# A change to a kernel

A Trainium2 kernel in raw Bass. Each change is traced through the code before it is run; then its result is given, and at the end why.

## The inputs

The reference program's inputs, by name, type and shape:

~~~text
x: float32 [3125, 128]
src: int32 [100000]
dst: int32 [100000]
edge_weight: float32 [100000]
L0_gnn_W1: float32 [3, 128, 128]
L0_gnn_b1: float32 [3, 128]
L0_gnn_W2: float32 [3, 128, 128]
L0_gnn_b2: float32 [3, 128]
L0_gnn_gamma: float32 [3, 128]
L0_gnn_beta: float32 [3, 128]
L1_gnn_W_in: float32 [128, 32]
L1_gnn_b_in: float32 [32]
L1_gnn_Wl0: float32 [32, 128]
L1_gnn_bl0: float32 [128]
L1_gnn_Wr0: float32 [32, 128]
L1_gnn_br0: float32 [128]
L1_gnn_att0: float32 [4, 32]
L1_gnn_bo0: float32 [128]
L1_gnn_g0: float32 [128]
L1_gnn_be0: float32 [128]
L1_gnn_Wl1: float32 [128, 128]
L1_gnn_bl1: float32 [128]
L1_gnn_Wr1: float32 [128, 128]
L1_gnn_br1: float32 [128]
L1_gnn_att1: float32 [4, 32]
L1_gnn_bo1: float32 [128]
L1_gnn_g1: float32 [128]
L1_gnn_be1: float32 [128]
L1_gnn_Wl2: float32 [128, 128]
L1_gnn_bl2: float32 [128]
L1_gnn_Wr2: float32 [128, 128]
L1_gnn_br2: float32 [128]
L1_gnn_att2: float32 [4, 32]
L1_gnn_bo2: float32 [128]
L1_gnn_g2: float32 [128]
L1_gnn_be2: float32 [128]
L1_gnn_W_out: float32 [128, 128]
L1_gnn_b_out: float32 [128]
L2_gnn_hyperedge_weight: float32 [625]
L2_gnn_W: float32 [128, 128]
L2_gnn_b: float32 [128]
L3_gnn_mW1: float32 [257, 128]
L3_gnn_mb1: float32 [128]
L3_gnn_mW2: float32 [128, 128]
L3_gnn_mb2: float32 [128]
L3_gnn_uW1: float32 [256, 128]
L3_gnn_ub1: float32 [128]
L3_gnn_ln_g: float32 [128]
L3_gnn_ln_b: float32 [128]
L3_gnn_uW2: float32 [128, 128]
L3_gnn_ub2: float32 [128]
~~~

## The kernel

This version passes the check below. Parts that the changes do not touch are left out, as marked.

~~~python
from contextlib import ExitStack
from itertools import count
import concourse.bass as bass
from concourse import mybir
F32 = mybir.dt.float32
BF16 = mybir.dt.bfloat16
F16 = mybir.dt.float16
I32 = mybir.dt.int32
ALU = mybir.AluOpType
ACT = mybir.ActivationFunctionType
AX_X = mybir.AxisListType.X
N = 3125
E = 100000
# ... lines 14 to 16 left out
P = 125
WIN = N // P
TILES = E // P
RROWS = 100
TPR = TILES // RROWS
HALF = 4
QUADS = TILES // HALF
RING = 20
STAGES = RING // HALF
HELD = 18
TEAMS = QUADS + WIN - 1
BLOCKS = 14
BSTEPS = TEAMS // BLOCKS
BT = BSTEPS * HALF
SIDE_BLOCKS = BLOCKS // 2
GROUP = BSTEPS // 4
# ... lines 33 to 35 left out
STEPS = TEAMS * HALF
PAIR = 2 * HALF
LOOPS = TEAMS // 2
AHEAD = 4
PAD = STEPS + AHEAD * HALF
ACCW = D + 2 * HEADS + 1
ROW = D + HEADS
# ... lines 43 to 53 stand in the diff
FIELDS = 6
COLS = FIELDS * SIDE
UNIT = 16
FIVE = 5
assert QUADS % RING == 0 and RING % HALF == 0 and TILES % HALF == 0
assert TEAMS == BLOCKS * BSTEPS and BSTEPS % AHEAD == 0 and GROUP * AHEAD == BSTEPS and BT <= 128
assert TEAMS % AHEAD == 0 and COLS >= N and UNIT ** FIELDS <= 2 ** 24 and WIN % FIVE == 0
assert STEPS % PAIR == 0 and WIN * P == N and TILES * P == E
# ... lines 62 to 90 left out
    def sb(self, name, shape, dt=F32):
        return self.ctx.enter_context(self.nc.sbuf_tensor(f"{name}_{self.stage}", shape, dt))
# ... lines 93 to 101 left out
PIECES = ((0, 112), (112, P))
# ... lines 103 to 196 left out
def normalize(nc, y, eps, before=None, gain=None, shift=None, func=None, after=None, store=None):
# ... lines 198 to 250 left out
def normalize_to_features(nc, g, y, gain, shift, func, dst, onto=False):
    with Scope(nc) as sc:
# ... lines 253 to 256 left out
        grown = sc.sb("grown", [D, N]) if onto else dst
# ... lines 258 to 309 left out
def before(i, unit=1):
# ... lines 311 to 318 left out
def gather_rows(pool, i, p, table, rows, raw, now, key, shift, held_up, freed, fetched, staged, rows_in):
# ... lines 320 to 323 left out
    pool.tensor_scalar(now[:, p, :], raw[:, p, :], float(shift), 0.0, ALU.add, ALU.max).then_inc(staged[p], 1)
# ... lines 325 to 352 left out
def neighbour_sums(nc, g, table, y):
    width = D + 1
    with Scope(nc) as sc:
# ... lines 356 to 370 left out
        def _(pool):
            with pool.If(many_pairs(pool, g)):
                prime(pool, fetched, staged)
                pool.wait_ge(tabled, 16)
                with pool.Fori(0, LOOPS) as i:
                    for p in range(2):
                        gather_rows(pool, i, p, table, rows, raw, now, g.src_key, N // 2, held_up, [summed], fetched, staged, rows_in)
        @block.vector
        def _(dve):
            with dve.If(many_pairs(dve, g)):
# ... lines 381 to 386 left out
                with dve.Fori(0, LOOPS) as i:
# ... lines 388 to 391 left out
        def _(pe):
            with pe.If(many_pairs(pe, g)):
                prime(pe, summed)
                pe.wait_ge(ones_set, 1)
                with pe.Fori(0, LOOPS) as i:
# ... lines 397 to 401 left out
def after(k, lag=0):
    return k - lag + 1 + AHEAD
def by_engine(q, picks):
    return picks and q % PICK == PICK - 1
def gather_quads(pool, table, rows, now, held_up, staged, kept, rows_in, picks=False):
    with pool.Fori(0, QUADS // RING) as i:
        for q in range(RING):
# ... lines 409 to 411 left out
            hold(pool, kept, RING * i + q + 1, held_up)
# ... lines 413 to 415 left out
def pass_quads(sp, g, now, staged, rows_in, here, kept, step_done, held, fetch=None, fetched=(), fetching=None):
    def stage(n, group):
        sp.dma_start(now[:, n, :], g.tile_src[:, bass.ds(HALF * HALF * group, HALF * HALF)]).then_inc(staged[n], 16)
    def free(quad):
        last = sp.value_load(g.quad_done[0:1, bass.ds(quad, 1)], min_val=1 + AHEAD, max_val=TEAMS + AHEAD)
        sp.wait_ge(step_done, last)
        sp.sem_inc(kept, 1)
    def quads(i):
        for q in range(RING):
            if q >= held or not isinstance(i, int):
                free(RING * i + q - held)
            if fetch is not None and q % PICK == PICK - 3:
                fetch(i, q + 2)
            if by_engine(q, fetch is not None):
                hold(sp, rows_in[q], landed(i, HALF - 1), fetching)
                sp.wait_ge(fetched[q // PICK], landed(i, len(PIECES)))
# ... lines 432 to 436 left out
    sp.sem_inc(kept, RING)
# ... lines 438 to 440 left out
    with sp.Fori(1, QUADS // RING) as i:
        quads(i)
    for n in range(STAGES):
        sp.wait_ge(staged[n], landed(QUADS // RING))
def step_quads(nc, eng, g, k):
# ... lines 446 to 448 left out
    return four(g.step_quad, QUADS - 1), four(g.step_slot, RING - 1)
def step_places(nc, eng, g, k, n=AHEAD):
    _, got = nc.values_load_multi_w_load_instructions(g.place[0:1, bass.ds(3 * k, 3 * n)], engines=(eng.engine,), min_val=0, max_val=QUADS - 1,
                                                      skip_runtime_bounds_check_because="prepare counts them from the step and its window")
    slots = [nc.s_assert_within(v, 0, RING - 1, skip_runtime_bounds_check_because="prepare takes it modulo the ring") for v in got[1::3]]
    wins = [nc.s_assert_within(v, 0, WIN - 1, skip_runtime_bounds_check_because="prepare counts them up from 0, one for each later window") for v in got[2::3]]
    return list(zip(got[0::3], slots, wins))
def step_pairs(nc, eng, g, k):
    _, got = nc.values_load_multi_w_load_instructions(g.pair[0:1, bass.ds(2 * k, 2 * AHEAD)], engines=(eng.engine,), min_val=0, max_val=WIN - 1,
                                                      skip_runtime_bounds_check_because="prepare takes slots modulo the ring and counts windows up from 0")
    slots = [nc.s_assert_within(v, 0, RING - 1, skip_runtime_bounds_check_because="prepare takes it modulo the ring") for v in got[0::2]]
# ... lines 460 to 471 left out
def attention(nc, g, table, xl, xr, ft, att, own_att, own_logit):
    SOFT = 37
    with Scope(nc) as sc:
        rows = sc.sb("rows", [P, RING, HALF, ROW])
# ... lines 476 to 483 left out
        assert ends_at[-1] <= 2 * PAD
        logit, bent, values, picked = (g.both.bitcast(F32)[:, e - n:e] for n, e in zip(places, ends_at))
# ... lines 486 to 489 left out
        srcs = sc.sb("srcs", [P, GROUP * P], F16)
# ... lines 491 to 495 left out
        assert wide_tail + 3 * HEADS * P <= WIN * ROW
# ... lines 497 to 512 left out
        wide_srcs = turn[0:P, 0, 0:GROUP * P]
        held_up_too = sc.sem("held_up_too")
        srcs_in, laid, noded, mixed, evicted, stored, fetching, returned = (sc.sem(x) for x in ("srcs_in", "laid", "noded", "mixed", "evicted", "stored", "fetching", "returned"))
        fetched = [sc.sem(f"fetched{n}") for n in range(RING // PICK)]
        store = g.picked_rows
        names = ("held_up", "warm", "own_ready", "step", "soft", "here", "kept", "spread", "reduced", "scaled", "summed")
        held_up, warm, own_ready, step, soft, here, kept, spread, reduced, scaled, summed = (sc.sem(x) for x in names)
        names = ("made", "tailed", "weighted", "closed", "accd", "turned", "ends_ready", "ends_turned", "carry_ready", "carry_turned", "shifted", "exped", "weights_turned", "faded")
        made, tailed, weighted, closed, accd, turned, ends_ready, ends_turned, carry_ready, carry_turned, shifted, exped, weights_turned, faded = (sc.sem(x) for x in names)
        rows_in = [sc.sem(f"rows_in{q}") for q in range(RING)]
# ... lines 523 to 526 left out
        def _(pool):
            gather_quads(pool, table, rows, now, held_up, staged, kept, rows_in, picks=True)
        @block.sync
        def _(sp):
            def fetch(i, q):
                t = RING // PICK * i + q // PICK
                hold(sp, stored, landed(t, len(PIECES)), fetching)
                wide(sp, rows[:, q, HALF - 1, :], store[bass.ds(t, 1), :, :].rearrange("a p f -> (a p) f"), fetched[q // PICK])
            pass_quads(sp, g, now, staged, rows_in, here, kept, weighted, HELD, fetch, fetched, fetching)
            sp.wait_ge(mixed, len(CUTS) * (PICKS + 1))
# ... lines 537 to 539 left out
        def _(act):
            begin(act, made, tailed)
            act.copy(warmed[:, :], g.eps[0:P, :]).then_inc(warm, 1)
            def load_spread(k, q):
                act.wait_ge(spread, after(k, AHEAD))
                act.dma_start(hot_t[:, q, :], g.hots_t[bass.ds(k, 1), :, :].rearrange("a p n -> (a p) n")).then_inc(hot_t_in[q], 16)
            def load_hot(c, q):
                act.wait_ge(made, after(c, AHEAD))
                act.dma_start(hot[:, q, :], g.hots[bass.ds(c, 1), :, :].rearrange("a p n -> (a p) n")).then_inc(hot_in[q], 16)
            def widen(c, m, i, q):
                act.wait_ge(hot_in[q], landed(m))
                act.wait_ge(closed, after(c, 2))
# ... lines 552 to 560 stand in the diff
                act.wait_ge(mixed, len(CUTS) * (t + 2))
                if not (isinstance(t, int) and t == 0):
                    act.wait_ge(stored, landed(t - 1, len(PIECES)))
                act.copy(picked, mixture).then_inc(evicted, 1)
                act.wait_ge(evicted, t + 1)
                wide(act, store[bass.ds(t, 1), :, :].rearrange("a p f -> (a p) f"), picked, stored)
            def weigh(b):
                act.wait_ge(shifted, b + 1)
                act.activation(weight[:, :, :], weight[:, :, :], ACT.Exp).then_inc(exped, 1)
# ... lines 570 to 610 stand in the diff
                    c = last + AHEAD * i + q
                    widen(c, last // AHEAD + i, i, q)
                    load_hot(c + 2, (q + 2) % AHEAD)
            for q in range(AHEAD):
                widen(TEAMS - AHEAD + q, TEAMS // AHEAD - 1, GROUP - 1, q)
                if q < 2:
                    load_hot(TEAMS - AHEAD + q + 2, q + 2)
            for q in range(2):
                act.wait_ge(hot_t_in[q], landed(TEAMS // AHEAD))
            act.wait_ge(stored, landed(PICKS - 1, len(PIECES)))
            act.wait_ge(srcs_in, landed(LAST + 1))
        @block.tensor
        def _(pe):
# ... lines 624 to 648 left out
            def pick(t, r):
                pe.wait_ge(noded, len(CUTS) * t + r + 1)
                if r == 0 and not (isinstance(t, int) and t == 0):
                    pe.wait_ge(evicted, t)
                for w in range(*CUTS[r]):
                    ins = pe.matmul(mixture, hot_n[:, w, :], xr[:, w, :], start=w == 0, stop=w == WIN - 1)
                ins.then_inc(mixed, 1)
            def softmax(b, more=True, picked_by=None):
                if picked_by is not None:
                    hold(pe, evicted, picked_by, held_up_too)
                hold(pe, summed, after(BSTEPS * b + BSTEPS - 1), held_up_too)
                for h in range(HEADS):
                    ins = pe.transpose(turn[0:BT, 0, h * P:(h + 1) * P], logit[:, :, h], g.ident[0:P, 0:P])
                ins.then_inc(turned, 1)
                hold(pe, ends_ready, b + 1, held_up_too)
                for k in range(2):
                    ins = pe.transpose(turn[0:HEADS, 1, k * BT:(k + 1) * BT], ends[:, k, :], g.ident[0:BT, 0:BT])
                ins.then_inc(ends_turned, 1)
                hold(pe, carry_ready, b + 1, held_up_too)
                for k in range(2):
                    ins = pe.transpose(turn[0:BT, 1, 2 * BT + k * HEADS:2 * BT + (k + 1) * HEADS], carry_t[:, k, :], g.ident[0:HEADS, 0:HEADS])
                ins.then_inc(carry_turned, 1)
                places = step_places(nc, pe, g, BSTEPS * b + BSTEPS + 1) if more else None
                hold(pe, exped, b + 1, held_up_too)
                for n, t in enumerate((weight, mx)):
                    for h in range(HEADS):
                        pe.transpose(turn[0:P, n, h * BT:(h + 1) * BT], t[:, h, :], g.ident[0:BT, 0:BT])
                pe.matmul(sums[:, 0, 256:256 + HEADS], slot[:, :], delta[:, :], start=True, stop=True).then_inc(weights_turned, 1)
                return places
# ... lines 678 to 710 stand in the diff
                    sum_rows(TEAMS - BSTEPS + AHEAD * i + q, q)
        @block.vector
        def _(dve):
            begin(dve, scaled, reduced, summed, weighted, accd)
            def point(t, i, r):
                lo, hi = CUTS[r]
                dve.wait_ge(mixed, len(CUTS) * t + r + 1)
                src = wide_srcs.rearrange("p (t e) -> p t e", e=P)[:, bass.ds(i, 1), :].broadcast_to([P, hi - lo, P])
                dve.tensor_tensor(hot_n[:, lo:hi, :], src, each(nodes[:, lo:hi], P), ALU.is_equal).then_inc(noded, 1)
            link = Link(dve, step)
# ... lines 721 to 727 stand in the diff
                left = xl[:, w:w + FIVE, :]
                for part in range(3):
                    link(dve.tensor_copy(parts[:, part, w:w + FIVE, :], left))
                    if part < 2:
                        link(dve.tensor_tensor(rest[:, :, :], left, parts[:, part, w:w + FIVE, :], ALU.subtract))
                    left = rest[:, :, :]
            dve.sem_inc(own_ready, 1)
# ... lines 735 to 743 left out
            def logits(k, i, q):
# ... lines 745 to 747 left out
                dve.scalar_tensor_tensor(out=z[:, p, :, :], in0=zp[:, p, :, 0:D], scalar=0.0, in1=rows_of(own_att, HALF), op0=ALU.max, op1=ALU.mult).then_inc(scaled, 1)
                yield
                dve.wait_ge(scaled, after(k))
                dve.wait_ge(summed, after(k, 2))
                dve.tensor_reduce(bent[:, p, :, :], z[:, p, :, :].rearrange("p j (h c) -> p j h c", h=HEADS), AX_X, ALU.add).then_inc(reduced, 1)
                yield
                dve.wait_ge(reduced, after(k))
# ... lines 755 to 761 stand in the diff
                                  rows[:, bass.ds(at, 1), :, 0:D].rearrange("p a j (h c) -> p (a j) h c", h=HEADS),
                                  tail[:, bass.ds(HALF * AHEAD * i + HALF * q, HALF), 0:HEADS].unsqueeze(3).broadcast_to([P, HALF, HEADS, HID]), ALU.mult).then_inc(weighted, 1)
            def add_team(c, q, w):
                dve.wait_ge(closed, after(c))
                dve.wait_ge(accd, after(c, 1))
                row = g.acc[:, bass.ds(w, 1), 0:ACCW]
                dve.tensor_tensor(row, row, sums[:, q % 2:q % 2 + 1, 0:ACCW], ALU.add).then_inc(accd, 1)
            def softmax(b):
# ... lines 770 to 806 left out
                first = g.first[:, bass.ds(BT * b, BT)]
                dve.wait_ge(weights_turned, b + 1)
                s.run(dve.tensor_copy(tail[:, :, 0:HEADS], turn[0:P, 0, 0:HEADS * BT].rearrange("p (h s) -> p s h", h=HEADS)))
                s.run(dve.tensor_tensor(tail[:, :, HEADS:2 * HEADS], turn[0:P, 1, 0:HEADS * BT].rearrange("p (h s) -> p s h", h=HEADS), each(first, HEADS), ALU.mult))
                s.run(dve.tensor_copy(tail[:, :, 2 * HEADS:2 * HEADS + 1], first.unsqueeze(2)))
                w = window_of(dve, g, BSTEPS * b)
                dve.wait_ge(faded, b + 1)
                acc = g.acc[:, bass.ds(w, 1), :].rearrange("p w f -> p (w f)")
                body = acc[:, 0:D].rearrange("p (h c) -> p h c", h=HEADS)
                s.run(dve.tensor_tensor(body, body, fade[:, :].unsqueeze(2).broadcast_to([P, HEADS, HID]), ALU.mult))
                s.run(dve.tensor_tensor(acc[:, D:D + HEADS], acc[:, D:D + HEADS], fade[:, :], ALU.mult))
                s.run(dve.tensor_tensor(acc[:, D + HEADS:D + 2 * HEADS], acc[:, D + HEADS:D + 2 * HEADS], sums[:, 0, 256:256 + HEADS], ALU.subtract))
# ... lines 819 to 832 stand in the diff
                    if picking:
                        choose(b, i, q)
                    for stage, _ in enumerate(logits(k, i, q)):
                        if stage == 0:
                            if q == 0:
                                pairs = step_pairs(nc, dve, g, c)
# ... lines 839 to 857 stand in the diff
                for q in range(AHEAD):
                    c = last + AHEAD * i + q
                    weigh(c, i, q, pairs[q][0])
                    if q > 1 or not isinstance(i, int):
                        add_team(c - 2, (q - 2) % AHEAD, pairs[q][1])
            close(0)
            with dve.Fori(1, GROUP) as i:
# ... lines 865 to 868 left out
def message_sums(nc, g, table, own):
    width = D + 1
    with Scope(nc) as sc:
        rows = sc.sb("rows", [P, RING, HALF, D])
# ... lines 873 to 882 left out
        kept, here = sc.sem("kept"), sc.sem("here")
        names = ("held_up", "acc_clear", "made", "weighed", "turned", "copied", "spread", "added", "active", "tailed", "weighted", "summed", "accd")
        held_up, acc_clear, made, weighed, turned, copied, spread, added, active, tailed, weighted, summed, accd = (sc.sem(x) for x in names)
        rows_in = [sc.sem(f"rows_in{q}") for q in range(RING)]
# ... lines 887 to 890 left out
        def _(pool):
            gather_quads(pool, table, rows, now, held_up, staged, kept, rows_in)
        @block.sync
        def _(sp):
            pass_quads(sp, g, now, staged, rows_in, here, kept, added, HALF)
        @block.scalar
        def _(act):
            begin(act, made, copied, active)
            def load_hot(k, q):
                act.wait_ge(made, after(k, AHEAD))
                act.dma_start(hot[:, q, :], g.hots[bass.ds(k, 1), :, :].rearrange("a p n -> (a p) n")).then_inc(hot_in[q], 16)
            def widen(k, m, q):
                act.wait_ge(hot_in[q], landed(m))
                act.wait_ge(summed, after(k, AHEAD))
                act.copy(onehot[:, q, :, 0:P], hot[:, q, :].rearrange("p (j n) -> p j n", n=P)).then_inc(made, 1)
# ... lines 906 to 913 left out
            for q in range(AHEAD):
                load_hot(q, q)
            for q in range(2):
                widen(q, 0, q)
            copy_turned(0, 0)
            rounds = TEAMS // AHEAD
            with act.Fori(0, rounds - 1) as i:
                for q in range(AHEAD):
                    k = AHEAD * i + q
                    copy_turned(k + 1, 1 - q % 2)
                    widen(k + 2, i + (q + 2) // AHEAD, (q + 2) % AHEAD)
                    load_hot(k + AHEAD, q)
                    apply(k, q % 2)
            for q in range(AHEAD):
                k = TEAMS - AHEAD + q
                copy_turned(k + 1, 1 - q % 2)
                widen(k + 2, rounds - 1, (q + 2) % AHEAD)
                apply(k, q % 2)
        @block.tensor
        def _(pe):
# ... lines 934 to 956 left out
            def team(k, q):
                spread_rows(k, q % 2)
                turn_rows(k + 2, (q + 2) % AHEAD)
                if not (isinstance(k, int) and k == 0):
# ... lines 961 to 965 left out
            with pe.Fori(1, TEAMS // AHEAD) as i:
# ... lines 967 to 970 left out
        def _(dve):
# ... lines 972 to 989 left out
            def team(i, q, quad, slot):
                k, p = AHEAD * i + q, q % 2
                first = isinstance(k, int)
                if not (first and k < 1):
# ... lines 994 to 999 left out
                if not (first and k < 2):
# ... lines 1001 to 1008 left out
            with dve.Fori(1, TEAMS // AHEAD) as i:
# ... lines 1010 to 1022 left out
def scatter_to_sources(nc, g, table, y, out, plus, first=None):
    wide = N + 1
    chunks = [(k, min(512, N - 512 * k)) for k in range((N + 511) // 512)]
    with Scope(nc) as sc:
# ... lines 1027 to 1031 left out
        nodes = sc.sb("nodes", [P, wide], F16)
# ... lines 1033 to 1049 left out
        def _(pool):
            with pool.If(many_pairs(pool, g)):
                prime(pool, fetched, staged)
                pool.iota(nodes[:, :], pattern=[[1, wide]], base=-(N // 2), channel_multiplier=0,
                          allow_small_or_imprecise_dtypes=True).then_inc(noded, 1)
                pool.wait_ge(tabled, 16)
                with pool.Fori(0, LOOPS) as i:
# ... lines 1057 to 1059 left out
        def _(dve):
            with dve.If(many_pairs(dve, g)):
# ... lines 1062 to 1064 left out
                with dve.Fori(0, LOOPS) as i:
# ... lines 1066 to 1083 left out
                if first is not None:
                    dve.wait_ge(flat_ready, 1)
                    for k, v in enumerate(first):
                        dve.tensor_copy(v.unsqueeze(2), flat[:, 0:2 * WIN].rearrange("p (w k) -> p w k", k=2)[:, :, k:k + 1])
        @block.tensor
        def _(pe):
            with pe.If(many_pairs(pe, g)):
# ... lines 1091 to 1095 left out
                with pe.Fori(0, LOOPS) as i:
# ... lines 1097 to 1109 left out
                if first is not None:
# ... lines 1111 to 1114 left out
def count_pairs(nc, g, counts, loads):
    EIGHT, LEAD = 2 * AHEAD, AHEAD
    ROUNDS = TEAMS // EIGHT
    with Scope(nc) as sc:
        nodes = sc.sb("nodes", [P, SIDE], F16)
        hot = sc.sb("hot", [P, AHEAD, HALF, SIDE], BF16)
        spread_slots = sc.sb("spread_slots", [P, EIGHT, HALF * P], F16)
# ... lines 1122 to 1134 left out
        kept = lambda i: before(i, 16 * len(PIECES))
        turned_by = lambda k, lag=0: k - lag + 1 + EIGHT
        @block.sync
        def _(sp):
# ... lines 1139 to 1151 left out
            with sp.Fori(0, ROUNDS - 1) as i:
# ... lines 1153 to 1159 left out
            for n in range(EIGHT // 2):
                sp.wait_ge(hot_t_kept[n], kept(ROUNDS))
                sp.wait_ge(hot_kept[n], kept(ROUNDS))
            sp.wait_ge(loaded, 16 * len(loads))
        @block.gpsimd
        def _(pool):
# ... lines 1166 to 1172 left out
            with pool.Fori(0, ROUNDS - 1) as i:
# ... lines 1174 to 1177 left out
        def _(dve):
# ... lines 1179 to 1182 left out
            def make_hot_t(i, p):
# ... lines 1184 to 1186 left out
                if p % 2 == 0:
                    dve.wait_ge(hot_t_kept[p // 2], kept(i))
# ... lines 1189 to 1199 left out
            with dve.Fori(0, ROUNDS - 1) as i:
# ... lines 1201 to 1208 left out
        def _(pe):
# ... lines 1210 to 1235 left out
            with pe.Fori(0, ROUNDS - 1) as i:
# ... lines 1237 to 1247 left out
        def _(act):
# ... lines 1249 to 1251 left out
            def place(i, p):
                i, p = i + p // EIGHT, p % EIGHT
                k = EIGHT * i + p
                if p % 2 == 0:
                    act.wait_ge(hot_kept[p // 2], kept(i))
# ... lines 1257 to 1266 left out
            with act.Fori(0, ROUNDS - 1) as i:
# ... lines 1268 to 1278 left out
def sums_from_counts(nc, g, pairs, counts, weight, x, out, plus):
    low = HYPER // P
    chunks = [(k, min(512, N - 512 * k)) for k in range((N + 511) // 512)]
    RISE, KEEP, KINDS = 6, 6, 5
    TOP = FIELDS - 1
    with Scope(nc) as sc:
# ... lines 1285 to 1319 left out
        def _(dve):
# ... lines 1321 to 1323 left out
            for t in range(WIN + TOP - 1):
# ... lines 1325 to 1339 left out
                for w, f in in_hand(t):
# ... lines 1341 to 1343 left out
                    dve.tensor_scalar(high[:, f, :], left[:, w % RISE, :], float(UNIT) ** -f, ROUND, ALU.mult, ALU.add).then_inc(raised[f], 1)
                for w, f in in_hand(t):
                    dve.wait_ge(digit[f], w + 1)
                    dve.scalar_tensor_tensor(out=left[:, w % RISE, :] if f > 1 else field(w, 0), in0=field(w, f), scalar=-float(UNIT) ** f,
# ... lines 1348 to 1363 left out
            link(dve.tensor_scalar(flag[:, 0:1], flag[:, 0:1], float(UNIT ** FIELDS), None, ALU.is_ge))
# ... lines 1365 to 1372 left out
            link(dve.tensor_scalar(flag[:, 1:2], total[:, 1:2], float(E), None, ALU.not_equal))
# ... lines 1374 to 1406 left out
def cut_rows(dve, link, y, rest, parts, cut, count=WIN):
# ... lines 1408 to 1415 left out
def sums_to_sources(nc, g, table, pairs, y, out, plus=None, count=WIN, meanwhile=None):
    chunks = [(k, min(512, N - 512 * k)) for k in range((N + 511) // 512)]
# ... lines 1418 to 1459 left out
def sums_to_hyperedges(nc, g, table, pairs, y):
    low = HYPER // P
    with Scope(nc) as sc:
# ... lines 1463 to 1491 left out
        def _(pe):
# ... lines 1493 to 1497 left out
            with pe.Fori(0, WIN // FIVE) as i:
# ... lines 1499 to 1514 left out
        def _(act):
            prime(act, copied)
            with act.Fori(0, WIN // FIVE) as i:
# ... lines 1518 to 1524 left out
def prepare(nc, g, sc, src, dst, edge_weight, x, nodes):
# ... lines 1526 to 1531 left out
    g.first = sc.sb("first", [P, PAD])
# ... lines 1533 to 1535 left out
    g.both = sc.sb("both", [P, 2 * PAD], I32)
    unit = g.both[:, 0:PAD]
    g.src_unit, g.src_lo = (g.both.bitcast(F32)[:, n * PAD:(n + 1) * PAD] for n in range(2))
    g.weight = sc.sb("weight", [P, WIN])
    g.beyond = sc.sb("beyond", [P, WIN])
    steps = sc.sb("steps", [P, TEAMS + 2], I32)
    g.team_win = steps[0:1, :]
    g.lane = sc.sb("lane", [P, 1])
# ... lines 1544 to 1552 stand in the diff
        LATER = WIN - 1
        src_i = s1.sb("src_i", [RROWS, rlen], I32)
        dst_i = s1.sb("dst_i", [RROWS, rlen], I32)
        pre_i = s1.sb("pre_i", [RROWS, rlen], I32)
        src_row, dst_row, ew_row = (s1.sb(k, [RROWS, rlen]) for k in ("src_row", "dst_row", "ew_row"))
        ew_rest = [s1.sb(f"ew_rest{k}", [RROWS, rlen]) for k in range(2)]
        dst_parts, src_parts, ew_parts = ([s1.sb(f"{x}{k}", [RROWS, rlen], BF16) for k in range(n)] for x, n in (("dst_part", 2), ("src_part", 2), ("ew_part", 3)))
        first_row = s1.sb("first_row", [RROWS, rlen], BF16)
        ones = s1.sb("ones", [RROWS, P])
        thousand = s1.sb("thousand", [RROWS, 1])
        previous = s1.sb("previous", [RROWS, 1])
        bounds = s1.sb("bounds", [RROWS, LATER])
        below, reached, border = (s1.sb(k, [RROWS, LATER]) for k in ("below", "reached", "border"))
        bound, later = s1.sb("bound", [LATER, 1]), s1.sb("later", [LATER, 1])
        kept_ones = s1.sb("kept_ones", [LATER, 2, rlen // 2])
        junk = s1.sb("junk", [LATER, 2, rlen // 2])
# ... lines 1569 to 1573 left out
        pick = s1.sb("pick", [RROWS, TPR, STEPS], BF16)
        got = s1.sb("got", [P, STEPS])
        from_ = s1.sb("from", [P, STEPS])
        valid = s1.sb("valid", [P, STEPS])
        half = STEPS // 2
        teams = s1.sb("teams", [P, TEAMS])
        tile = s1.sb("tile", [P, STEPS])
        win = s1.sb("win", [P, TEAMS])
        tile_src = s1.sb("tile_src", [P, TILES + RING * HALF], I32)
        quad = s1.sb("quad", [P, TEAMS])
# ... lines 1584 to 1590 stand in the diff
            names = ("sourced", "src_cut", "dst_parted", "src_parted", "ew_cut", "ew_left", "natural", "tiled", "picks", "picked", "kept", "x_in", "slotted", "rows_turned", "rows_kept", "tabled", "halved")
            sourced, src_cut, dst_parted, src_parted, ew_cut, ew_left, natural, tiled, picks, picked, kept, x_in, slotted, rows_turned, rows_kept, tabled, halved = (s2.sem(k) for k in names)
            bank = s2.ps("bank", [P, 8, 512])
            border_rows = bank[0:LATER, 4:6, 0:rlen // 2]
            has_border, rows_below = bank[0:LATER, 0, 0:1], bank[0:LATER, 0, 1:2]
            teams_past, quads_past = bank[:, 1, 0:TEAMS], bank[:, 1, 256:256 + QUADS]
            nat = bank[:, 6:8, :]
            block = s2.block()
            @block.sync
            def _(sp):
                sp.dma_start(dst_i[:, :], dst.rearrange("(r l) -> r l", l=rlen)).then_inc(dst_in, 16)
                sp.dma_start(pre_i[1:RROWS, :], dst[rlen - 1:E - 1].rearrange("(r l) -> r l", l=rlen)).then_inc(pre_in, 16)
                sp.dma_start(pre_i[0:1, 1:rlen], dst[0:rlen - 1].rearrange("(r l) -> r l", r=1)).then_inc(pre_in, 16)
                sp.dma_start(src_i[:, :], src.rearrange("(r l) -> r l", l=rlen)).then_inc(src_in, 16)
# ... lines 1605 to 1612 stand in the diff
                sp.wait_ge(x_in, 16 * len(PIECES))
            @block.gpsimd
            def _(pool):
                pool.memset(pre_i[0:1, 0:1], -1).then_inc(pre_set, 1)
                pool.memset(g.ident[:, :], 0.0).then_inc(zeroed, 1)
                for out, pattern, base, by in ((bounds, [[P, LATER]], P, 0), (bound, [[0, 1]], P, P), (later, [[0, 1]], 1, 1), (teams, [[1, TEAMS]], 0, 0),
# ... lines 1619 to 1625 left out
            def _(act):
                act.wait_ge(sourced, 1)
                act.copy(src_parts[0][:, :], src_row[:, :]).then_inc(src_cut, 1)
# ... lines 1629 to 1641 left out
            def _(dve):
# ... lines 1643 to 1647 left out
                link(dve.memset(thousand[:, :], float(rlen)))
                for t, v in ((g.slot, -1.0), (g.first, 0.0), (g.ew, 0.0), (g.key, -1.0), (g.src_lo, -2000.0), (g.src_unit, 1.0), (g.src_key, -9000.0)):
# ... lines 1650 to 1656 left out
                dve.wait_ge(drawn, 9)
                link(dve.tensor_copy(previous[:, :], pre_i[:, 0:1]))
                last = dst_row[:, rlen - 1:rlen]
                link(dve.tensor_scalar(below[:, :], bounds[:, :], last, None, ALU.is_gt))
                link(dve.tensor_scalar(reached[:, :], bounds[:, :], last, None, ALU.is_le))
                link(dve.scalar_tensor_tensor(out=border[:, :], in0=bounds[:, :], scalar=previous[:, :], in1=reached[:, :], op0=ALU.is_gt, op1=ALU.mult))
                dve.sem_inc(bordered, 1)
# ... lines 1664 to 1670 stand in the diff
                dve.sem_inc(dst_parted, 1)
                dve.wait_ge(totalled, 1)
                link(dve.scalar_tensor_tensor(out=junk[:, :, :], in0=border_rows, scalar=bound[:, :], in1=kept_ones[:, :, :],
                                              op0=ALU.is_lt, op1=ALU.mult, accum_out=part[:, :]))
                link(dve.tensor_scalar(start[:, :], part[:, :], has_border, rows_below, ALU.mult, ALU.add))
                link(dve.tensor_scalar(start[:, :], start[:, :], -(HALF * P - 1) / 2, 1.0 / (HALF * P), ALU.add, ALU.mult))
                link(dve.tensor_scalar(start[:, :], start[:, :], ROUND, None, ALU.add))
                link(dve.tensor_scalar(start[:, :], start[:, :], -ROUND, float(QUADS - 1), ALU.add, ALU.min))
# ... lines 1679 to 1684 left out
                link(dve.tensor_tensor(src_parts[1][:, :], src_row[:, :], src_parts[0][:, :], ALU.subtract))
# ... lines 1686 to 1688 left out
                link(dve.scalar_tensor_tensor(out=over[:, :], in0=quads_past, scalar=float(1 + AHEAD), in1=teams[:, 0:QUADS], op0=ALU.add, op1=ALU.add))
                by_team = tile[:, :].rearrange("p (t j) -> p t j", j=HALF)
                link(dve.scalar_tensor_tensor(out=by_team, in0=each(win[:, :], HALF), scalar=-float(HALF), in1=by_team, op0=ALU.mult, op1=ALU.add))
                link(dve.tensor_scalar(tile[:, :], tile[:, :], eight[:, :], None, ALU.subtract))
                for b8 in range(TPR):
                    dve.tensor_scalar(pick[:, b8, :], tile[0:RROWS, :], float(b8), None, ALU.is_equal).then_inc(picks, 1)
# ... lines 1695 to 1704 left out
                for h in range(2):
                    link(dve.tensor_copy(tile_src[:, 0:TILES].rearrange("p (r b) -> p b r", b=TPR)[:, 4 * h:4 * h + 4, :],
                                         nat[:, h, 0:4 * RROWS].rearrange("p (b r) -> p b r", b=4)))
# ... lines 1708 to 1710 left out
                link(dve.tensor_scalar(slot[:, :], quad[:, :], -(RING - 1) / 2, 1.0 / RING, ALU.add, ALU.mult))
                link(dve.tensor_scalar(slot[:, :], slot[:, :], ROUND, None, ALU.add))
                link(dve.tensor_scalar(slot[:, :], slot[:, :], -ROUND, None, ALU.add))
                link(dve.scalar_tensor_tensor(out=slot[:, :], in0=slot[:, :], scalar=-float(RING), in1=quad[:, :], op0=ALU.mult, op1=ALU.add))
# ... lines 1715 to 1728 left out
                link(dve.scalar_tensor_tensor(out=g.slot[:, 0:STEPS].rearrange("p (t j) -> p t j", j=HALF), in0=each(win[:, :], HALF), scalar=-float(P),
# ... lines 1730 to 1732 left out
                link(dve.scalar_tensor_tensor(out=valid[:, :], in0=g.slot[:, 0:STEPS], scalar=float(P), in1=valid[:, :], op0=ALU.is_lt, op1=ALU.mult))
# ... lines 1734 to 1738 left out
                link(dve.tensor_scalar(field, from_[:, :], float(SIDE), None, ALU.is_ge))
                for f in range(2, FIELDS):
                    link(dve.scalar_tensor_tensor(out=field, in0=from_[:, :], scalar=float(f * SIDE), in1=field, op0=ALU.is_ge, op1=ALU.add))
                link(dve.scalar_tensor_tensor(out=lo, in0=field, scalar=-float(SIDE), in1=from_[:, :], op0=ALU.mult, op1=ALU.add))
                link(dve.scalar_tensor_tensor(out=lo, in0=lo, scalar=2000.0, in1=valid[:, :], op0=ALU.add, op1=ALU.mult))
                link(dve.tensor_scalar(lo, lo, -2000.0, None, ALU.add))
                link(dve.tensor_scalar(unit[:, 0:STEPS], field, float(4 << 23), float(127 << 23), ALU.mult, ALU.add))
                link(dve.scalar_tensor_tensor(out=key, in0=from_[:, :], scalar=9000.0 - N // 2, in1=valid[:, :], op0=ALU.add, op1=ALU.mult))
                link(dve.tensor_scalar(key, key, -9000.0, None, ALU.add))
                dve.wait_ge(picked, 3)
                link(dve.tensor_copy(two(g.first[:, 0:STEPS]), bank[:, 4:6, 0:half]))
# ... lines 1750 to 1752 left out
            def _(pe):
                pe.wait_ge(bordered, 1)
                for h in range(2):
                    pe.matmul(border_rows[:, h, :], border[:, :], dst_row[:, h * (rlen // 2):(h + 1) * (rlen // 2)], start=True, stop=True)
# ... lines 1757 to 1759 left out
                for b8 in range(TPR):
                    ins = pe.transpose(nat[:, b8 // 4, (b8 % 4) * RROWS:(b8 % 4 + 1) * RROWS], src_row[:, b8 * P:(b8 + 1) * P], g.ident[0:RROWS, 0:RROWS])
# ... lines 1762 to 1765 left out
                def take(parts, b):
                    for h in range(2):
                        for n, row in enumerate(parts):
                            for b8 in range(TPR):
                                ins = pe.matmul(bank[:, b + h, 0:half], row[:, b8 * P:(b8 + 1) * P], pick[:, b8, h * half:(h + 1) * half],
# ... lines 1771 to 1789 left out
def prepare_runs(nc, g, sc):
    g.brk = sc.sb("brk", [BT, BLOCKS, P + 1], BF16)
    g.head_run = sc.sb("head_run", [BT, BLOCKS, P], BF16)
    g.tail_run = sc.sb("tail_run", [BT, BLOCKS, P], BF16)
    g.whole_up = sc.sb("whole_up", [HEADS, BLOCKS, BT])
    g.whole_down = sc.sb("whole_down", [HEADS, BLOCKS, BT])
    g.joint = sc.sb("joint", [HEADS, BLOCKS, BT])
    g.joined = sc.sb("joined", [1, BLOCKS])
    g.acc = sc.sb("acc", [P, WIN, ACCW])
    with Scope(nc) as s1:
        krow = s1.sb("krow", [BT, BLOCKS, P])
        cols = s1.sb("cols", [BT, 3, BLOCKS, HEADS])
# ... lines 1802 to 1804 left out
        step, turned, taken, cols_ready, cols_turned, kept = (s1.sem(x) for x in ("step", "turned", "taken", "cols_ready", "cols_turned", "kept"))
        block = s1.block()
        @block.sync
        def _(sp):
            sp.wait_ge(taken, 1)
            for k in range(TEAMS, TURNED):
                wide(sp, g.hots_t[k, :, :], none[:, :], kept)
            sp.wait_ge(kept, 16 * len(PIECES) * (TURNED - TEAMS))
        @block.tensor
        def _(pe):
            for b in range(BLOCKS):
# ... lines 1816 to 1818 left out
            for k in range(3):
                for b in range(BLOCKS):
# ... lines 1821 to 1823 left out
        def _(dve):
# ... lines 1825 to 1829 left out
            link(dve.tensor_scalar(g.joined[:, :], g.first[0:1, 0:STEPS].rearrange("p (b s) -> p b s", s=BT)[:, :, 0], -1.0, 1.0, ALU.mult, ALU.add))
            for b in range(0, BLOCKS, 4):
                n = min(4, BLOCKS - b)
# ... lines 1833 to 1836 left out
            for b in range(BLOCKS):
# ... lines 1838 to 1857 left out
def layer0(nc, g, a, x, table, pairs):
    with Scope(nc) as sc:
        ft = sc.sb("ft", [128, N])
        ht = sc.sb("ht", [128, N])
# ... lines 1862 to 1905 left out
def attention_rows(nc, g, i, k, ft, w, att_w, bias, late, own, table, xr, xl, loads):
    per = 3
    groups = [range(v, min(v + per, WIN)) for v in range(0, WIN, per)]
    with Scope(nc) as sc:
# ... lines 1910 to 1914 left out
        def _(sp):
# ... lines 1916 to 1918 left out
            for n, part in enumerate((slice(0, 5 * per), slice(5 * per, WIN))):
# ... lines 1920 to 1955 left out
def layer1(nc, g, a, x, table):
# ... lines 1957 to 1962 left out
    with Scope(nc) as sc:
        ft = sc.sb("ft", [128, N])
# ... lines 1965 to 1980 left out
        with Scope(nc) as s1:
            f0 = s1.sb("f0", [HID, N])
# ... lines 1983 to 2049 left out
def layer2(nc, g, a, x, table, pairs):
    low = HYPER // P
    with Scope(nc) as sc:
# ... lines 2053 to 2057 left out
        ft = sc.sb("ft", [128, N])
# ... lines 2059 to 2072 left out
        scatter_to_sources(nc, g, table, he, ft, None, first=(g.weight[:, :], g.beyond[:, :]))
# ... lines 2074 to 2130 left out
def layer3(nc, g, a, x, table, out):
    with Scope(nc) as sc:
        at = sc.sb("at", [128, N])
# ... lines 2134 to 2244 left out
def program(nc, a, out, upto=4):
    table = nc.dram_tensor("node_table", (N, D), F32, kind="Internal").ap()
    rows = nc.dram_tensor("row_table", (N, ROW), F32, kind="Internal").ap()
    g = Graph()
    g.hots = nc.dram_tensor("hots", (TEAMS, P, HALF * P), BF16, kind="Internal").ap()
    g.hots_t = nc.dram_tensor("hots_t", (TURNED, P, HALF * P), BF16, kind="Internal").ap()
    g.slot_table = nc.dram_tensor("slot_table", (FIFTEEN, SIXTY, P), F16, kind="Internal").ap()
    pairs = nc.dram_tensor("pairs", (WIN, P, COLS), BF16, kind="Internal").ap()
# ... lines 2253 to 2269 left out
def kernel(**inputs):
# ... lines 2271 to 2275 left out
    for name in _INS:
        v = _np.ascontiguousarray(inputs[name])
        arrays[f"in_{name}"] = v
        args[name] = nc.dram_tensor(f"in_{name}", v.shape, mybir.dt.from_np(v.dtype), kind="ExternalInput").ap()
    out = nc.dram_tensor("out", (N, D), F32, kind="ExternalOutput").ap()
# ... lines 2281 to 2283 left out
~~~

## The check

Each version is built for the chip and then run in the instruction-level simulator with its race detector on. The run must end, and the outputs must be finite and agree with the reference within bounds. A version can fail by a data race, a semaphore race, a deadlock, NaN or inf, wrong values, a read of memory that it has not written, or a refusal by the build. The simulator fills memory that was never written with NaN and refuses most reads of bytes that still belong to an earlier tile. The race detector takes semaphore waits and drains, with what follows from them, as order. Queue order serves between TensorE's matmuls and transposes, except in the row-tile case below; on another engine it does not order a compute instruction's write after an earlier compute instruction's read, whatever the distance. It also counts as data races, when nothing orders them, two engines on one PSUM bank and 32-partition quadrant, reads included; two matmuls from different row tiles of one tiling mode into one bank and quadrant; and two Pool instructions in which different Q7 cores both read or both write the same 16 partitions, the cores being counted from each operand's start partition. A wait on an engine's compute instruction covers its earlier compute instructions. Most reads of SBUF or PSUM bytes last written under another tensor's name are refused, padding included.

## Change 1, to the kernel above

~~~diff
--- before.py
+++ after.py
@@ -43,11 +43,13 @@
 BIG = 1.0e30
 ROUND = 12582912.0
 EPS = 1e-5
-PICK = 4
+PICK = 10
+PER = 2
+FIRST = 2
 PICKS = QUADS // PICK
 CUTS = ((0, 9), (9, 17), (17, WIN))
-LAST = (PICKS - 2) // GROUP
-assert RING % PICK == 0 and PICK == HALF and E // RROWS == 2 * HALF * P and (PICKS - 2) % GROUP == 0 and LAST < BLOCKS - 1
+LAST = (PICKS - FIRST) // PER
+assert RING % PICK == 0 and FIRST <= GROUP and PER <= GROUP and E // RROWS == 2 * HALF * P and FIRST + PER * LAST == PICKS and LAST < BLOCKS - 1
 GROUPS = (WIN + 3) // 4
 CHUNK = 261
 SIDE = 2 * CHUNK
@@ -552,9 +554,9 @@
                 act.copy(hot32[:, q % 2, :], hot[:, q, :]).then_inc(made, 1)
                 act.copy(values[:, q % 2, :, D:ACCW], tail[:, bass.ds(HALF * AHEAD * i + HALF * q, HALF), :]).then_inc(tailed, 1)
             flat_srcs = g.picked_src.rearrange("t e -> (t e)")
-            def load_srcs(t, n=GROUP):
+            def load_srcs(t, n=PER):
                 act.dma_start(srcs[:, 0:n * P], flat_srcs[bass.ds(t * P, n * P)].partition_broadcast(P)).then_inc(srcs_in, 16)
-            def lay(m, n=GROUP):
+            def lay(m, n=PER):
                 act.wait_ge(srcs_in, landed(m))
                 act.copy(wide_srcs[:, 0:n * P], srcs[:, 0:n * P]).then_inc(laid, 1)
             def store_picked(t):
@@ -570,41 +572,51 @@
                 act.wait_ge(weights_turned, b + 1)
                 act.activation(fade[:, :], sums[:, 0, 256:256 + HEADS], ACT.Exp).then_inc(faded, 1)
                 act.wait_ge(soft, SOFT * b + SOFT)
-            load_srcs(0, 2)
+            load_srcs(0, FIRST)
             for q in range(2):
                 load_spread(q, q)
-            lay(0, 2)
+            lay(0, FIRST)
             act.wait_ge(laid, 1)
-            load_srcs(2)
-            for t in range(2):
+            load_srcs(FIRST)
+            for t in range(FIRST):
                 store_picked(t)
             lay(1)
             act.wait_ge(laid, 2)
-            load_srcs(GROUP + 2)
-            with act.Fori(0, GROUP) as i:
+            load_srcs(PER + FIRST)
+            def spreads(i):
                 for q in range(AHEAD):
                     load_spread(AHEAD * i + q + 2, (q + 2) % AHEAD)
-                store_picked(i + 2)
+            with act.Fori(0, PER) as i:
+                spreads(i)
+                store_picked(i + FIRST)
+            if PER < GROUP:
+                with act.Fori(PER, GROUP) as i:
+                    spreads(i)
             for q in range(2):
                 load_hot(q, q)
             weigh(0)
-            def block_of(b, picking):
-                with act.Fori(0, GROUP) as i:
-                    for q in range(AHEAD):
-                        k, c = BSTEPS * b + AHEAD * i + q, BSTEPS * b + AHEAD * i + q - BSTEPS
-                        widen(c, GROUP * b + i - GROUP, i, q)
-                        load_spread(k + 2, (q + 2) % AHEAD)
-                        load_hot(c + 2, (q + 2) % AHEAD)
-                    if picking:
-                        store_picked(GROUP * b + i + 2)
+            def group(b, i):
+                for q in range(AHEAD):
+                    k, c = BSTEPS * b + AHEAD * i + q, BSTEPS * b + AHEAD * i + q - BSTEPS
+                    widen(c, GROUP * b + i - GROUP, i, q)
+                    load_spread(k + 2, (q + 2) % AHEAD)
+                    load_hot(c + 2, (q + 2) % AHEAD)
+            def block_of(b, per):
+                if per:
+                    with act.Fori(0, per) as i:
+                        group(b, i)
+                        store_picked(PER * b + i + FIRST)
+                if per < GROUP:
+                    with act.Fori(per, GROUP) as i:
+                        group(b, i)
                 weigh(b)
             with act.Fori(1, LAST) as b:
                 lay(b + 1)
                 act.wait_ge(laid, b + 2)
-                load_srcs(GROUP * b + GROUP + 2)
-                block_of(b, True)
+                load_srcs(PER * b + PER + FIRST)
+                block_of(b, PER)
             with act.Fori(LAST, BLOCKS) as b:
-                block_of(b, False)
+                block_of(b, 0)
             last = TEAMS - BSTEPS
             with act.Fori(0, GROUP - 1) as i:
                 for q in range(AHEAD):
@@ -678,33 +690,42 @@
             def four_steps(b, i, places=None, picking=True):
                 for q in range(AHEAD):
                     k = BSTEPS * b + AHEAD * i + q
-                    if q or not isinstance(i, int):
+                    if q or not (isinstance(i, int) and i == 0):
                         sum_rows(k - BSTEPS - 1, (q - 1) % AHEAD)
                     if places is None:
                         places = step_places(nc, pe, g, k + 1)
                     if picking and q:
-                        pick(GROUP * b + i + 2, q - 1)
+                        pick(PER * b + i + FIRST, q - 1)
                     spread_rows(k + 1, GROUP * b + i + (q + 1) // AHEAD, (q + 1) % AHEAD, places[q])
-            for t in range(2):
+            for t in range(FIRST):
                 for r in range(len(CUTS)):
                     pick(t, r)
             pe.wait_ge(own_ready, 1)
             spread_rows(0, 0, 0, step_places(nc, pe, g, 0, 1)[0])
-            with pe.Fori(0, GROUP) as i:
+            def spreads(i, picking):
                 places = step_places(nc, pe, g, AHEAD * i + 1)
                 for q in range(AHEAD):
-                    if q:
-                        pick(i + 2, q - 1)
+                    if picking and q:
+                        pick(i + FIRST, q - 1)
                     spread_rows(AHEAD * i + q + 1, i + (q + 1) // AHEAD, (q + 1) % AHEAD, places[q])
-            def block_of(b, picking, picked_by):
-                four_steps(b, 0, softmax(b - 1, picked_by=picked_by), picking)
-                with pe.Fori(1, GROUP) as i:
-                    four_steps(b, i, None, picking)
+            with pe.Fori(0, PER) as i:
+                spreads(i, True)
+            if PER < GROUP:
+                with pe.Fori(PER, GROUP) as i:
+                    spreads(i, False)
+            def block_of(b, per, picked_by):
+                four_steps(b, 0, softmax(b - 1, picked_by=picked_by), per > 0)
+                if per > 1:
+                    with pe.Fori(1, per) as i:
+                        four_steps(b, i)
+                if per < GROUP:
+                    with pe.Fori(max(per, 1), GROUP) as i:
+                        four_steps(b, i, None, False)
                 sum_rows(BSTEPS * b - 1, AHEAD - 1)
             with pe.Fori(1, LAST) as b:
-                block_of(b, True, GROUP * b + 2)
+                block_of(b, PER, PER * b + FIRST)
             with pe.Fori(LAST, BLOCKS) as b:
-                block_of(b, False, PICKS)
+                block_of(b, 0, PICKS)
             softmax(BLOCKS - 1, more=False)
             with pe.Fori(0, GROUP) as i:
                 for q in range(AHEAD):
@@ -721,7 +742,7 @@
             link(dve.tensor_scalar(nodes[:, :], g.iota[0:P, 0:WIN], float(P), g.lane[:, :], ALU.mult, ALU.add))
             link(dve.tensor_scalar(nodes[:, :], nodes[:, :], float(-(N // 2)), None, ALU.add))
             dve.wait_ge(laid, 1)
-            for t in range(2):
+            for t in range(FIRST):
                 for r in range(len(CUTS)):
                     point(t, t, r)
             for w in range(0, WIN, FIVE):
@@ -755,7 +776,7 @@
                 dve.tensor_tensor(logit[:, s, :], bent[:, p, :, :], zp[:, p, :, D:ROW], ALU.add).then_inc(summed, 1)
             def choose(b, i, q):
                 if q < len(CUTS):
-                    point(GROUP * b + i + 2, i, q)
+                    point(PER * b + i + FIRST, i, q)
             def weigh(c, i, q, at):
                 dve.wait_ge(closed, after(c, 2))
                 dve.tensor_tensor(values[:, q % 2, :, 0:D].rearrange("p j (h c) -> p j h c", h=HEADS),
@@ -819,14 +840,20 @@
                 s.join()
                 assert s.n == SOFT, s.n
             dve.wait_ge(laid, 2)
-            with dve.Fori(0, GROUP) as i:
+            def alone(i, picking):
                 for q in range(AHEAD):
-                    choose(0, i, q)
+                    if picking:
+                        choose(0, i, q)
                     for _ in logits(AHEAD * i + q, i, q):
                         pass
+            with dve.Fori(0, PER) as i:
+                alone(i, True)
+            if PER < GROUP:
+                with dve.Fori(PER, GROUP) as i:
+                    alone(i, False)
             softmax(0)
             def both(b, i, picking):
-                first = isinstance(i, int)
+                first = isinstance(i, int) and i == 0
                 for q in range(AHEAD):
                     k = BSTEPS * b + AHEAD * i + q
                     c = k - BSTEPS
@@ -839,19 +866,23 @@
                             weigh(c, i, q, pairs[q][0])
                         elif q > 1 or not first:
                             add_team(c - 2, (q - 2) % AHEAD, pairs[q][1])
-            def block_of(b, picking):
-                both(b, 0, picking)
-                with dve.Fori(1, GROUP) as i:
-                    both(b, i, picking)
+            def block_of(b, per):
+                both(b, 0, per > 0)
+                if per > 1:
+                    with dve.Fori(1, per) as i:
+                        both(b, i, True)
+                if per < GROUP:
+                    with dve.Fori(max(per, 1), GROUP) as i:
+                        both(b, i, False)
                 ws = windows_of(nc, dve, g, BSTEPS * b - 2, 2)
                 for q in range(2):
                     add_team(BSTEPS * b - 2 + q, q + 2, ws[q])
                 softmax(b)
             with dve.Fori(1, LAST) as b:
                 dve.wait_ge(laid, b + 2)
-                block_of(b, True)
+                block_of(b, PER)
             with dve.Fori(LAST, BLOCKS) as b:
-                block_of(b, False)
+                block_of(b, 0)
             last = TEAMS - BSTEPS
             def close(i):
                 pairs = step_pairs(nc, dve, g, last + AHEAD * i)
@@ -1544,9 +1575,9 @@
     g.step_quad, g.step_slot, g.quad_done = steps[32:33, 0:TEAMS + 1], steps[64:65, 0:TEAMS + 1], steps[96:97, 0:QUADS]
     g.place = sc.sb("place", [1, 3 * (TEAMS + 1)], I32)
     g.pair = sc.sb("pair", [1, 2 * TEAMS], I32)
-    g.picked_src = nc.dram_tensor("picked_src", (PICKS + GROUP, P), F16, kind="Internal").ap()
     g.picked_rows = nc.dram_tensor("picked_rows", (PICKS, P, ROW), F32, kind="Internal").ap()
     g.features = nc.dram_tensor("features", (D, N), F32, kind="Internal").ap()
+    g.picked_src = nc.dram_tensor("picked_src", (PICKS + PER, P), F16, kind="Internal").ap()
     g.tile_src = nc.dram_tensor("tile_src", (P, TILES + RING * HALF), I32, kind="Internal").ap()
     with Scope(nc) as s1:
         rlen = E // RROWS
@@ -1584,7 +1615,7 @@
         slot = s1.sb("slot_", [P, TEAMS])
         over = s1.sb("over", [P, QUADS])
         slot_rows = s1.sb("slot_rows", [SIXTY, FIFTEEN, P], F16)
-        src16 = s1.sb("src16", [RROWS, P], F16)
+        src16 = s1.sb("src16", [RROWS, 2, P], F16)
         with Scope(nc) as s2:
             names = ("dst_in", "pre_in", "src_in", "ew_in", "pre_set", "zeroed", "drawn", "step", "bordered", "totalled", "compared", "summed")
             dst_in, pre_in, src_in, ew_in, pre_set, zeroed, drawn, step, bordered, totalled, compared, summed = (s2.sem(k) for k in names)
@@ -1605,8 +1636,8 @@
                 sp.dma_start(ew_row[:, :], edge_weight.rearrange("(r l) -> r l", l=rlen)).then_inc(ew_in, 16)
                 wide(sp, x[:, :, :], by_window(nodes), x_in)
                 sp.wait_ge(halved, 1)
-                sp.dma_start(g.picked_src[0:PICKS, :], src16[1:RROWS:2, :]).then_inc(kept, 16)
-                sp.dma_start(g.picked_src[PICKS:PICKS + GROUP, :], src16[0:GROUP, :]).then_inc(kept, 16)
+                sp.dma_start(g.picked_src[0:PICKS, :], src16[4:RROWS:5, 1, :]).then_inc(kept, 16)
+                sp.dma_start(g.picked_src[PICKS:PICKS + PER, :], src16[0:PER, 0, :]).then_inc(kept, 16)
                 sp.wait_ge(tiled, 1)
                 sp.dma_start(g.tile_src, tile_src[:, :]).then_inc(kept, 16)
                 sp.wait_ge(kept, 16 * 3)
@@ -1664,7 +1695,7 @@
                 dve.wait_ge(src_in, 16)
                 link(dve.tensor_copy(src_row[:, :], src_i[:, :]))
                 dve.sem_inc(sourced, 1)
-                link(dve.tensor_scalar(src16[:, :], src_row[:, rlen - P:rlen], float(-(N // 2)), None, ALU.add))
+                link(dve.tensor_scalar(src16[:, :, :], src_row[:, :].rearrange("r (h e) -> r h e", h=2)[:, :, rlen // 2 - P:rlen // 2], float(-(N // 2)), None, ALU.add))
                 dve.sem_inc(halved, 1)
                 link(dve.tensor_copy(dst_parts[0][:, :], dst_row[:, :]))
                 link(dve.tensor_tensor(dst_parts[1][:, :], dst_row[:, :], dst_parts[0][:, :], ALU.subtract))
~~~

### Trace

1. The hunks, in order.
 - Constants: `PICK` 4→10, new `PER = 2` and `FIRST = 2`, `LAST` and its assert rewritten.
 - ScalarE: `load_srcs` and `lay` default to `PER` windows of `srcs` and `wide_srcs`; the spread and block loops are split at `PER`; semaphores laid, srcs_in, stored, evicted.
 - TensorE: `four_steps`, `spreads`, `block_of` and the `picked_by` counts (mixed, noded, evicted; the mixture and turn PSUM).
 - VectorE: the startup `point`, `choose`, `alone`, `both`, `block_of`.
 - DRAM: `picked_src` becomes (PICKS + PER, P) and is declared later.
 - `src16` becomes [RROWS, 2, P], with two DMAs and one `tensor_scalar` changed.

2. Constants. TILES = 800, QUADS = 200, TEAMS = 224, BLOCKS = 14, BSTEPS = 16, GROUP = 4. PICKS = 200 // 10 = 20 and LAST = 18 // 2 = 9. The assert: 20 % 10 = 0, 2 ≤ 4 twice, 1000 = 2·4·125, 2 + 18 = 20, 9 < 13. All true. The dropped clause `PICK == HALF` was what the old `src16[1:RROWS:2, :]` needed: four quads are two rows of 1000 edges. Step 3 checks whether the new stride replaces it.

3. Do the picked sources name the right edges? `by_engine` takes q = 9 and 19, so pick t is quad 10t + 9, and `rows[:, q, HALF - 1, :]` is its last tile, 40t + 39. Its edges are 5000t + 4875 to 5000t + 4999, which is row 5t + 4, offsets 875 to 999. `src16[4:RROWS:5, 1, :]` takes rows 4, 9, …, 99, twenty of them, and h = 1 with 375:500 is offset 875:1000. The match is exact. Input and output of the `tensor_scalar` are both [100, 2, 125], in SBUF, starting at partition 0. Values lie within ±1562, exact in fp16. The source offset of 125 elements is 250 bytes, a multiple of 2.

4. Is all of `picked_src` written before it is read? Rows 0:20 come from the first DMA and rows 20:22 from `src16[0:PER, 0, :]`, which the same `tensor_scalar` wrote. `halved` orders both DMAs after it, and `sp.wait_ge(kept, 16 * 3)` still counts three DMAs. The largest load is `load_srcs(PER * b + PER + FIRST)` at b = 8: t = 20, n = 2, rows 20 and 21. It stays in bounds. The filler is laid nowhere, as step 5 shows.

5. ScalarE counts. Loads: one with `FIRST`, one at t = 2, one at t = 4, then b = 1..8, eleven in all. `lay(b + 1)` waits landed(9) at b = 8, the tenth load, which starts at t = 18; picks 18 and 19 are the last. The closing `landed(LAST + 1)` = landed(10) covers the eleventh. Each `load_srcs` follows a wait on laid, so the copy has read `srcs` before the DMA rewrites it. Both copy and load span 250 elements, and `point` indexes i = 0 or 1 only, so nothing beyond the laid columns is read.

6. Do the three engines agree on which t is picked where? Startup: t = 0, 1. The spread loops `Fori(0, PER)`: t = 2, 3 on all three. Block b: ScalarE runs i = 0, 1 with `store_picked(PER * b + i + FIRST)`. TensorE runs `four_steps(b, 0, …, per > 0)`, then `Fori(1, 2)`, then `Fori(2, 4)` without picks. VectorE does the same through `both`. b = 1 gives 4, 5; b = 4 gives 10, 11; b = 8 gives 18, 19. With per = 0 the loops are `Fori(1, GROUP)` after i = 0, and ScalarE runs `Fori(0, GROUP)`. Each block keeps four groups.

7. The mixed offset: `store_picked` waits 3(t + 2), where picks 0 to t finished would by their own increments give 3(t + 1). Does this starve? `point` waits 3t + r + 1 before anything for t = 0 is mixed, and the final wait is `len(CUTS) * (PICKS + 1)` = 63 against 60 matmul increments. All three forms carry the same offset of three, an opening credit whose line is left out. With it, `point` waits for the same cut of pick t − 1, which protects `hot_n`. The credit depends on CUTS, not on PICK.

8. A one-trip `Fori(1, 2)` may hand back an integer 1 or a register. Would that skip work? `four_steps` now tests `isinstance(i, int) and i == 0`, so i = 1 still runs `sum_rows(k - BSTEPS - 1, 3)`, and `first` in `both` has the same form, so `add_team(c - 2, …)` runs for q = 0, 1. Either kind is counted right.

9. PSUM turn. Could TensorE's softmax overwrite sources that VectorE still reads, or collide with `lay`? `softmax(b - 1, picked_by=PER * b + FIRST)`: before block b the picks are 0 to 2b + 1, a count of 2b + 2, which equals the hold. At b = 1 it is 4, at b = 8 it is 18, for b ≥ 9 it is 20. An evicted pick implies its mixed matmuls, and so its points. In the other direction `lay(b + 1)` follows `act.wait_ge(soft, SOFT * b + SOFT)` in the preceding `weigh`, and `dve.wait_ge(laid, b + 2)` precedes the points. `lay(1)` follows `store_picked(1)`. The Trainium skill's PSUM page makes any two engines on one bank and quadrant a collision; these waits separate the uses seen here.

10. Does the fetch overwrite a live ring slot? At q = 7 sync has just run free(20i + 7 − 18) = quad 20(i − 1) + 9, exactly the quad in slot 9. At q = 17 it frees 20(i − 1) + 19, and slot 19 is fetched. In round 0 the slots are new. `fetch` uses t = 2i + q // 10 with q = 9 or 19, and `fetched[q // PICK]` has indices 0 and 1 of two semaphores, each advanced once a round and awaited at `landed(i, len(PIECES))`.

11. Deadlock: sync stalls at quad 10t + 7 until pick t is stored. A step k never needs a quad above k. Pick 2 is stored around step 3 and needed at 27; pick 10 is stored in block 4, group 0, near step 67, against 107; pick 19 is stored in block 8, group 1, near step 135, against 197. Picks come at 2 per 16 steps and are used at 1.6, so the lead grows. `store_picked(t)` itself waits on stored(t − 1), for a DMA that ScalarE has already issued.

12. Lines 409 to 415 and 432 to 436, which gather three rows in a picked quad and restage `now`, are left out. The printed part uses `by_engine` and `landed(i, HALF - 1)` consistently; no conclusion is drawn about the rest. Space: `src16` grows by 250 bytes a partition, `fetched` shrinks from five semaphores to two, and `srcs` is unchanged. The SBUF total cannot be formed. Moving `picked_src` in DRAM renames nothing, and every user refers to `g.picked_src`.

13. Weighing. No fault follows from the printed lines. The riskiest new access is the sync fetch into `rows[:, 9, HALF - 1, :]` at the wider stride; `free(RING * i + q - held)` two positions earlier closes it, and the stride-5 slice of `src16` names exactly its edges. The remaining doubt is the unseen staging code where `PICK == HALF` once held. The forecast is a pass.

Verdict before the run: it passes the check (chance of passing: 86 in 100).

### Result

The version passed the check. It also gave the right result on a Trainium2 chip.

## Why change 1 passed

A near version deadlocked:

~~~text
DeadlockException: Deadlock detected!
simulate(): machine quiescent with 22 timeline(s) still parked — deadlock:
  Core 0: DVE waits for PE, PE waits for DVE.
  The program has branches, so an instruction said to be still to come may never run.
  Core 0: DVE is stuck at I-33477 (FusedRegOps, just before kernel.py:782): closed_34 (Sem213) is 7 and must be >= 8. PE I-11298 (Matmult, kernel.py:659) adds 1 on each pass of its loop, and PE is stuck in that loop at I-11620; 22 more instructions would add to it.
[cut]
~~~

From that version to this one:

~~~diff
--- before.py
+++ after.py
@@ -691,5 +691,5 @@
                 for q in range(AHEAD):
                     k = BSTEPS * b + AHEAD * i + q
-                    if q or not isinstance(i, int):
+                    if q or not (isinstance(i, int) and i == 0):
                         sum_rows(k - BSTEPS - 1, (q - 1) % AHEAD)
                     if places is None:
@@ -854,5 +854,5 @@
             softmax(0)
             def both(b, i, picking):
-                first = isinstance(i, int)
+                first = isinstance(i, int) and i == 0
                 for q in range(AHEAD):
                     k = BSTEPS * b + AHEAD * i + q
~~~

With `PER = 2`, `with pe.Fori(1, per) as i:` and its `dve` twin make one trip, for group 1. The easiest break was taking that trip for group 0, where there is no earlier row to close.

The near version tested `isinstance(i, int)` alone. Its deadlock fits a one-trip `Fori` that hands its body a plain 1. The builder's code for that is not printed, but the old and new tests differ only for an integer other than 0, so the two runs bear it out. In group 1 of block 1, TensorE then skips `sum_rows(3, 3)`, and VectorE's `first` skips `add_team` for teams 2 and 3.

The message agrees. With an opening credit of four, which `after` implies, `closed` at 7 means rows 0 to 2. The wait just before `dve.tensor_tensor(values...` is `dve.wait_ge(closed, after(c, 2))`, and 8 makes c = 5, which needs row 3. PE waits for DVE, likely in `sum_rows(4, 0)` for the `accd` of the skipped team 2; its wait is left out.

Here `isinstance(i, int) and i == 0` in both engines keeps those calls. The deciding rule, from code and message, is that each counted wait needs its increments. The passing kernel had the old test too, but its loop `Fori(1, GROUP)` makes three trips, likely with a register.

The trace in hindsight. The forecast was right, and step 8 decided it: it saw the one-trip `Fori(1, 2)` and that `i == 0` keeps `sum_rows` and `add_team` for group 1. It left open integer or register; the near run points to an integer.

Step 5 is false in "Each `load_srcs` follows a wait on laid": `load_srcs(0, FIRST)` follows none and needs none, so ten of the eleven do. Step 12 lists lines 409 to 415 as left out, but line 412, the `hold` on `kept`, is printed.

Steps 7 and 12 rested on left-out lines: the opening credit of three on `mixed`, and the gather and staging code. Step 11's claim on which quad a step needs also rested on left-out preparation. The pass settles these for the simulator, and the chip run gave the right result. Step 13 ranked the fetch as riskiest; no run tests that.

To carry over. When a split loop can shrink to a single trip, check every `isinstance(i, int)` test in its body: one that means "first group" must also test the value, in both engines that count on the calls it guards.
